# A change to a kernel

A Trainium2 kernel in raw Bass. Each change is traced through the code before it is run; then its result is given, and at the end why.

## The inputs

The reference program's inputs, by name, type and shape:

~~~text
x: float32 [16, 128, 256]
ctx_2048: float32 [16, 128, 256]
g_xattn: float32 [2]
g_ffn: float32 [2]
L0_xattn_Wq: float32 [128, 128]
L0_xattn_bq: float32 [128]
L0_xattn_Wk: float32 [128, 128]
L0_xattn_bk: float32 [128]
L0_xattn_Wv: float32 [128, 128]
L0_xattn_bv: float32 [128]
L0_xattn_Wo: float32 [128, 128]
L0_xattn_bo: float32 [128]
L0_ffn_gate_w: float32 [32, 256]
L0_ffn_bias_corr: float32 [32]
L0_ffn_up_w: float32 [32, 128, 256]
L0_ffn_down_w: float32 [32, 256, 128]
L0_ffn_shared_up_w: float32 [512, 256]
L0_ffn_shared_down_w: float32 [256, 512]
L1_xattn_gamma: float32 []
L1_ffn_gate_w: float32 [8, 256]
L1_ffn_expert_gate: float32 [8, 176, 256]
L1_ffn_expert_up: float32 [8, 176, 256]
L1_ffn_expert_down: float32 [8, 256, 176]
L1_ffn_shared_gate: float32 [352, 256]
L1_ffn_shared_up: float32 [352, 256]
L1_ffn_shared_down: float32 [256, 352]
~~~

## The kernel

This version passes the check below. Parts that the changes do not touch are left out, as marked.

~~~python
from contextlib import ExitStack
import numpy as np
import concourse.bass as bass
from concourse import mybir
F32 = mybir.dt.float32
BF16 = mybir.dt.bfloat16
U32 = mybir.dt.uint32
I32 = mybir.dt.int32
ALU = mybir.AluOpType
ACT = mybir.ActivationFunctionType
AX = mybir.AxisListType
P = 128
NB, C, T = 16, 128, 256
E0, H0, CAP, K0 = 32, 128, 128, 4
HS = 512
E1, I1, ISH = 8, 176, 352
EPS = 1e-5
U = 4
GB = 4
NGRP = NB // GB
N_ENGINES = 5
K1 = 2
NT = NB * C * K1 // P + E1 - 1
# ... lines 24 to 30 stand in the diff
TERMS = ((0, 0), (1, 0), (2, 0), (0, 1), (1, 1), (0, 2))
class Waits:
    def __init__(self, engine):
        self.engine = engine
        self.passed = {}
    def wait_ge(self, sem, value):
        if value > self.passed.get(sem.name, 0):
# ... lines 38 to 44 stand in the diff
        self.K = P // self.tiles
        self.scale = float(R) ** -0.5
        one = lambda what: sem(f"{name}_{what}")
        slots = lambda what, n: [sem(f"{name}_{what}{k}") for k in range(n)]
        self.stat, self.ve, self.xn, self.max, self.rr, self.on, self.x = (
            one(w) for w in ("stat", "ve", "xn", "max", "rr", "on", "x"))
        self.rs, self.res1, self.res2 = (one(w) for w in ("rs", "res1", "res2"))
        self.kc, self.cut0, self.cut1, self.va, self.mt, self.exp, self.oe = (
            one(w) for w in ("kc", "cut0", "cut1", "va", "mt", "exp", "oe"))
        self.sc, self.vt, self.mtT, self.st, self.pv, self.rb, self.pm = (
            one(w) for w in ("sc", "vt", "mtT", "st", "pv", "rb", "pm"))
        self.n0 = NB if before else 0
        if before:
            self.ldc, self.sp, self.mrow = before.ldc, before.sp, before.mrow
            self.den, self.num, self.rT = before.den, before.num, before.rT
        else:
            self.ldc, self.sp, self.mrow = slots("ldc", U), slots("sp", 2), slots("mrow", 2)
            self.den, self.num, self.rT = (one(w) for w in ("den", "num", "rT"))
        if self.first:
# ... lines 64 to 73 stand in the diff
    def ahead(self, t, k):
        n = self.H * t + k + self.lead
        head = n % self.H
        return n // self.H, head ^ 1 if self.tiles == 2 else head, n
    def row_of_max(self, k):
        return 8 * (k % self.tiles) + k // self.tiles
def within(b):
    return 0 <= b < NB
def part_of(m, k):
    return m[:, k, :, :]
def attention_sp(e, w, A, M, loads):
    H, NQ = A.H, A.NQ
    for t in A.steps():
        b0, b1, b2, b4, b5 = t + 4, t + 3, t + 1, t - 1, t - 2
        if within(b0):
            w.wait_ge(A.vt, b0 - U + 1)
            if A.first:
                w.wait_ge(A.kp, b0 - U + 1)
            else:
                w.wait_ge(A.kc, b0 - U + 1)
            e.dma_start(M["Cb"][b0 % U][:, :], M["ctx_d"][:, b0, :]).then_inc(A.ldc[b0 % U], 16)
        def reciprocals():
            w.wait_ge(A.rr, b5 + 1)
            w.wait_ge(A.rb, b5 - 1)
            e.dma_start(M["rT"][b5 % 2][0:H, :], M["rdn"][:, 0:2 * H]).then_inc(A.rT, 16)
# ... lines 99 to 110 left out
        if within(b4):
            w.wait_ge(A.oe, (NQ // 2) * (b4 + 1))
            w.wait_ge(A.rr, b4)
            e.dma_start(M["dn"][:, 0:2 * H], M["OS"][1:98:32, 0:NQ, :]).then_inc(A.den, 16)
            w.wait_ge(A.pm, b4 - 1)
            e.dma_start(M["on"][b4 % 2][:, :], M["OS"][0:P:NQ, 0:NQ, :]).then_inc(A.num, 16)
        if within(b2):
            w.wait_ge(A.mt, b2 + 1)
            w.wait_ge(A.st, A.NP * (b2 - U + 1))
            e.dma_start(M["QS"][b2 % U][A.K - 1:P:A.K, :, 0, :], M["mxT"][b2 % 2][0:H, :]).then_inc(A.mrow[b2 % 2], 16)
            if b2 > 0:
                loads(e, w, b2 - 1)
        elif t >= NB - 1:
            loads(e, w, t)
# ... lines 125 to 131 stand in the diff
            w.wait_ge(A.yb, bx + 1)
            e.tensor_tensor(M["X"][:, bx, :], M["X"][:, bx, :], M["rd"][:, :], ALU.add).then_inc(A.x, 1)
        if within(bn):
            w.wait_ge(A.ve, bn + 1)
            w.wait_ge(A.xn, bn - 1)
            e.tensor_tensor(M["rs"][bn % 2][:, :], M["ve"][bn % 2][:, :], M["mhalf"][:, :], ALU.pow).then_inc(A.rs, 1)
            if A.first:
                w.wait_ge(A.rs, bn + 1)
                w.wait_ge(A.kp, bn)
                e.tensor_scalar(M["Xn"][:, :], M["X"][:, bn, :], M["mv"][bn % 2][:, 0:1], M["rs"][bn % 2][:, 0:1],
                                ALU.subtract, ALU.mult).then_inc(A.xn, 1)
        if within(b0) and A.first:
# ... lines 144 to 166 stand in the diff
            e.tensor_tensor(part_of(S, 2), Q[:, :, :], part_of(S, 1), ALU.subtract).then_inc(A.res2, 1)
def attention_act(e, w, A, M):
    H, NQ, NP, M1 = A.H, A.NQ, A.NP, M["M1"]
    def rows_out(b):
        w.wait_ge(A.mtT, b + 1)
        w.wait_ge(A.mrow[b % 2], 16 * ((A.n0 + b) // 2))
        e.activation(M["mxT"][b % 2][0:H, :], M1[0:H, 256:512], ACT.Copy).then_inc(A.mt, 1)
    def values_out(b, half):
        w.wait_ge(A.pv, NQ * b + 2 * half + 2)
        w.wait_ge(A.den, 16 * (A.n0 + b))
        w.wait_ge(A.num, 16 * (A.n0 + b))
        e.activation(M["OS"][:, 2 * half:2 * half + 2, :], M["O"][:, :].rearrange("p (g t) -> p g t", g=2),
                     ACT.Copy).then_inc(A.oe, 1)
    def exponentials(b, m):
        pair = NP * b + m
        w.wait_ge(A.st, pair + 1)
        w.wait_ge(A.pv, pair // 2 - 1)
        e.activation(M["PX"][pair % 4][:, :], M["ST"][pair % 2][:, :], ACT.Exp, scale=A.scale).then_inc(A.exp, 1)
    for t in A.steps():
        b0, b2, b3, b4, b6 = t + 4, t + 1, t, t - 1, t - 3
        Q, S = M["QKc"][b0 % 2], M["QKs"][b0 % 2]
        if A.first and within(b6):
            w.wait_ge(A.pm, b6 + 1)
            w.wait_ge(A.x, b6)
            e.activation(M["rd"][:, :], M1[:, 0:256], ACT.Identity,
                         bias=M["bog"][:, 0:1], scale=M["tg"][:, 0:1]).then_inc(A.yb, 1)
        for m in range(NP):
            if within(b3):
                exponentials(b3, m)
            if A.first:
                if m == 0 and within(b0):
# ... lines 198 to 200 left out
                    e.activation(Q[:, 1, :], M1[:, 256:512], ACT.Identity, bias=M["bk"][:, 0:1]).then_inc(A.kc, 1)
# ... lines 202 to 205 left out
                if m == 5 and within(b3):
                    values_out(b3, 0)
            else:
                if m == 0 and within(b0):
# ... lines 210 to 244 stand in the diff
            row, g = A.where(kc)
            QS = QSs[c % U][row:row + A.K - 2, g, :, :]
# ... lines 247 to 250 left out
        def for_exponential(a):
            row, g = A.where(k)
# ... lines 253 to 270 left out
    def values(b, quad, *halves):
        w.wait_ge(A.va, b + 1)
        n = NQ * b + quad
        w.wait_ge(A.oe, n // 2)
        w.wait_ge(A.exp, NP * b + 2 * quad + 2)
        for a in halves:
            for u in range(4):
                pair = NP * b + 2 * quad + u // 2
                got = e.matmul(M["O"][32 * u:32 * u + 32, 256 * (quad % 2):256 * (quad % 2) + 256],
                               M["VA"][b % 2][:, a, 4 * quad + u, :],
                               M["PX"][pair % 4][:, 512 * (u % 2) + 256 * a:512 * (u % 2) + 256 * a + 256],
                               start=(a == 0), stop=(a == 1))
        if a == 1:
            got.then_inc(A.pv, 1)
    def keys_of(b):
# ... lines 286 to 292 stand in the diff
                got = e.matmul(M1[:, 128 * a:128 * a + 128], keys, M["Wv"][:, :], start=True, stop=True)
# ... lines 294 to 328 stand in the diff
                if k == 1 and within(b0):
                    projections(b0)
                if k in (2, 3) and within(b4):
                    values(b4, 3, k - 2)
# ... lines 333 to 336 left out
                if k == 9 and within(b2):
                    context(b2)
                if k == 12 and within(b5):
                    denominators(b5)
# ... lines 341 to 358 stand in the diff
        w.wait_ge(M["w_x"], 16)
# ... lines 360 to 366 stand in the diff
        e.bn_aggr(M["mv"][b % 2][:, :], M["st6"][b % 2][:, :]).then_inc(A.stat, 1)
        w.wait_ge(A.stat, 2 * b + 2)
        w.wait_ge(A.rs, b - 1)
        e.tensor_scalar(M["ve"][b % 2][:, :], M["mv"][b % 2][:, 1:2], EPS, None, ALU.add).then_inc(A.ve, 1)
    def maximum(t, k):
        b, head, n = A.ahead(t, k)
        if within(b):
            w.wait_ge(A.sc, n + 1)
            w.wait_ge(A.mtT, b - 1)
            e.tensor_reduce(M["mx"][b % 2][:, :, A.row_of_max(head)], M["S"][n % 2][:, :].rearrange("p (a s) -> p a s", a=2),
# ... lines 377 to 386 stand in the diff
        e.reciprocal(M["rdn"][:, 0:2 * H], M["dn"][:, 0:2 * H]).then_inc(A.rr, 1)
    def normalized(b):
        w.wait_ge(A.num, 16 * (A.n0 + b + 1))
# ... lines 390 to 396 stand in the diff
            if A.first:
                if k == 0 and within(bn):
                    statistics(bn)
                if k == 0 and within(b5):
                    reciprocals(b5)
                if k == 10 and within(b2):
                    w.wait_ge(A.vt, b2 + 1)
                    w.wait_ge(A.pv, NQ * (b2 - 1))
# ... lines 405 to 408 left out
                    got.then_inc(A.va, 1)
                if k == 13 and within(b5):
                    normalized(b5)
            else:
                if k == 0:
                    if within(bn):
# ... lines 415 to 445 stand in the diff
def up_chunk(n):
    return n // 4, n % 4
def ffn0_sp(e, w, G, A, M, d):
    w.wait_ge(A.st, A.NP * NB)
    for x in range(EARLY, PLACES):
        e.dma_start(M["EW"][x], M["ew_d"][x, :, :]).then_inc(G.late, 16)
# ... lines 452 to 458 stand in the diff
        if x + PLACES < E0:
            w.wait_ge(G.ed, x + 1)
# ... lines 461 to 466 left out
        for got in holes(e, M, d, n):
# ... lines 468 to 471 left out
def ffn0_pool(e, w, G, M):
    for g in range(NGRP):
        w.wait_ge(G.bn, 3 * g + 3)
# ... lines 475 to 487 stand in the diff
        for b in range(GB):
            n = GB * g + b
            w.wait_ge(G.xn, n + 1)
# ... lines 491 to 520 left out
    def places():
        w.wait_ge(G.dve, G.at["S4"])
# ... lines 523 to 527 left out
    def table(q):
        w.wait_ge(G.dve, G.at["OH", q])
# ... lines 530 to 541 left out
    w.wait_ge(A.oe, A.NQ // 2 * NB)
    w.wait_ge(A.yb, NB)
# ... lines 544 to 559 left out
    w.wait_ge(M["w_e"], 16 * EARLY)
# ... lines 561 to 567 stand in the diff
                                  M["ident"][:, :])
            got.then_inc(G.et, 1)
# ... lines 570 to 581 left out
        if 0 <= y < E0:
            w.wait_ge(G.es, y + 1)
            w.wait_ge(G.xs, NB)
            w.wait_ge(G.ey, y - 1)
            e.matmul(BK[5 + y % 2][:, 0:T], M["EH"][y % 2], M["EW"][y % PLACES][:, 256:512],
                     start=True, stop=True).then_inc(G.ed, 1)
def ffn0_act(e, w, G, M):
    BK = M["BK"]
    def relu_squared(*chunks):
        for n in chunks:
# ... lines 592 to 594 left out
            w.wait_ge(G.dn, GB * ((n - 6) // 4 + 1))
# ... lines 596 to 598 left out
    def copied_out(g):
        w.wait_ge(G.row, 16 * NGRP)
        for n in range(GB * g, GB * g + GB):
            w.wait_ge(G.dn, n + 1)
            e.activation(M["XN"][:, n, :], BK[5 + n % 2][:, 0:256], ACT.Copy, scale=M["tg"][:, 1:2]).then_inc(G.xs, 1)
    for g in range(NGRP):
        w.wait_ge(G.tp, g + 1)
        for a in range(2):
            e.activation(M["XT0"][:, a, 512 * g:512 * g + 512], BK[3 * (g % 2) + a], ACT.Copy).then_inc(G.xt, 1)
# ... lines 608 to 617 left out
    for x in range(E0 + 1):
        if x < E0:
            w.wait_ge(G.et, x + 1)
            w.wait_ge(G.eu, x - 1)
            e.activation(M["XeT"][x % 2][:, :], BK[x % 2][:, 0:T], ACT.Copy).then_inc(G.ex, 1)
# ... lines 623 to 627 left out
def route_dve(e, w, G, M):
    Gr, K, N = 8, K0, NB * K0
    sc, sb, t = M["sc"], M["scb"][:, :, 0:E0], M["rt"]
    done = [0]
    def step(got):
        got.then_inc(G.dve, 1)
        done[0] += 1
        w.wait_ge(G.dve, done[0])
# ... lines 636 to 665 left out
        got = e.max(M["MV"][:, b, :], sb[:, b, :])
# ... lines 667 to 669 left out
        got = e.match_replace(M["mr"][:, b, :], M["MV"][:, b, :], M["scb"][:, b, :], -TOP)
# ... lines 671 to 673 left out
    A = Ah[:, E0:E0 + NB * E0]
# ... lines 675 to 678 left out
    G.at["S4"] = done[0]
    ae, key, wd = M["ae"], M["key"], M["wd"]
    e.tensor_tensor(by_expert(ae), by_expert(A), experts(M["eb"][:, :]), ALU.mult)
    step(e.tensor_tensor(wd, sc[:, :, :], by_expert(A), ALU.mult))
# ... lines 683 to 688 stand in the diff
        got = e.max(M["K8"][:, b, :], key[:, b, :])
    step(got)
    ki, ci, ei = M["ki"], M["ci"], M["ei"]
    step(e.tensor_copy(ki, M["K8"][:, :, 0:K]))
# ... lines 693 to 696 left out
    R, RR, OH = M["R"], M["RR"], M["OC"]
    step(e.tensor_tensor(R, numbers, each(ei, E0), ALU.is_equal))
    e.tensor_scalar(RR[:, :, 0, :], R, M["pcol"][:, 0:1], None, ALU.mult)
    of_batch = lambda m: m.rearrange("p (b k) e -> p b k e", k=K)
    batch = M["iota"][:, 0:NB].unsqueeze(2).unsqueeze(3).to_broadcast([P, NB, K, E0])
    e.tensor_tensor(of_batch(RR[:, :, 1, :]), of_batch(R), batch, ALU.mult)
    at = M["iota"][:, 0:CAP].unsqueeze(1).to_broadcast([P, 16, CAP])
    for q in range(4):
        step(e.tensor_tensor(OH[:, 16 * q:16 * q + 16, :], at, each(ci, CAP)[:, 16 * q:16 * q + 16, :], ALU.is_equal))
        G.at["OH", q] = done[0]
    tab = M["BK"][7]
    w.wait_ge(G.tab, 4)
# ... lines 709 to 725 stand in the diff
        for b in range(GB * g, GB * g + GB):
            w.wait_ge(A.x, b + 1)
            got = e.bn_stats(M["f6"][:, b, :], M["X"][:, b, :])
# ... lines 729 to 734 left out
        e.tensor_scalar(M["fve"][:, GB * g:GB * g + GB], mv[:, GB * g:GB * g + GB, 1], EPS, None, ALU.add).then_inc(G.bn, 1)
    def normed_rows(g):
        w.wait_ge(G.rs, g + 1)
# ... lines 738 to 744 stand in the diff
    e.memset(M["scb"][:, :, E0:E0 + K0], TOP)
    e.memset(M["onesh"][:, :], 1.0)
    e.tensor_copy(M["beforeh"][:, :], M["before"][:, :])
# ... lines 748 to 755 left out
    def shared_added(g):
        w.wait_ge(G.xs, GB * g + GB)
        x, y = (M[m][:, GB * g:GB * g + GB, :].rearrange("p b t -> p (b t)") for m in ("X", "XN"))
        e.tensor_tensor(x, x, y, ALU.add).then_inc(G.xa, 1)
    for g in range(NGRP - 1):
        shared_added(g)
    for x in range(E0 + 1):
        if x == E0 // 2:
            shared_added(NGRP - 1)
        if x < E0:
            h = M["EH"][x % 2]
            w.wait_ge(G.er, x + 1)
            e.tensor_tensor(h, h, h, ALU.mult).then_inc(G.es, 1)
        y = x - 1
# ... lines 770 to 776 stand in the diff
        self.bn, self.rs, self.xn, self.tp, self.xt, self.lg = (one(w) for w in ("bn", "rs", "xn", "tp", "xt", "lg"))
        self.dve, self.sm, self.ex, self.pos, self.scat = (one(w) for w in ("dve", "sm", "ex", "pos", "scat"))
        self.gate, self.up, self.si, self.hu, self.fd, self.fx = (one(w) for w in ("gate", "up", "si", "hu", "fd", "fx"))
        self.ldx, self.sty, self.base = X.sty, [one(f"sty{u}") for u in range(4)], 16 * E0 // 4
        self.th, self.ht, self.ey, self.di, self.dj = (one(w) for w in ("th", "ht", "ey", "di", "dj"))
        self.ldy = self.ldx + [one(f"ldy{u}") for u in range(4)]
        self.ldy_from = [self.base + 16 * len(range(u, NT, 4)) for u in range(4)] + [0] * 4
        self.x, self.st = one("x"), one("st")
        self.at = {}
# ... lines 786 to 793 left out
def ffn1_pe(e, w, G, M):
    BK, XN, XT = M["BK"], M["XN1"], M["XT1"]
    def transposed(g):
        for b in range(GB):
            n = GB * g + b
            w.wait_ge(G.xn, n + 1)
# ... lines 800 to 834 left out
    def counts():
        w.wait_ge(G.dve, G.at["C"])
# ... lines 837 to 856 left out
    w.wait_ge(G.dve, G.at["ET"])
# ... lines 858 to 861 left out
    for i in range(NT + 3):
# ... lines 863 to 886 left out
        if 0 <= j < NT:
            w.wait_ge(G.ht, j + 1)
            w.wait_ge(G.fx, NB)
            w.wait_ge(G.ey, j - 1)
# ... lines 891 to 894 left out
def ffn1_act(e, w, G, M):
    BK = M["BK"]
    for g in range(NGRP):
        w.wait_ge(G.tp, g + 1)
        for a in range(2):
            e.activation(M["XT1"][:, a, 512 * g:512 * g + 512], BK[3 * (g % 2) + a][:, :], ACT.Copy).then_inc(G.xt, 1)
    w.wait_ge(G.sm, 1)
    e.activation(flat(M["pr"]), flat(M["lc"]), ACT.Exp).then_inc(G.ex, 1)
    for g in range(NGRP):
        for k, (lo, size) in enumerate(SHARED):
            n = len(SHARED) * g + k
            w.wait_ge(G.gate, n + 1)
            w.wait_ge(G.fd, GB * (g - 1))
            e.activation(M["HS"][0:size, hidden_slot(g, k), :], shared_banks(M, n)[0][0:size, :], ACT.Silu).then_inc(G.si, 1)
    for i in range(NT + 3):
        if i < NT:
            w.wait_ge(G.tp, NGRP + i + 1)
            w.wait_ge(G.up, N_SHARED + i - 1)
            e.activation(M["XeT1"][i % 2][:, :], BK[2 * (i % 2)][:, 0:T], ACT.Copy).then_inc(G.xt, 1)
# ... lines 914 to 919 left out
        if 0 <= j < NT:
            w.wait_ge(G.fd, NB + j + 1)
            w.wait_ge(G.sty[j % 4], 16 * (j // 4))
            e.activation(M["YE"][j % 4][:, :], BK[1 if j % 2 else 7][:, 0:T], ACT.Copy).then_inc(G.ey, 1)
def ffn1_pool(e, w, G, M):
    for g in range(NGRP):
# ... lines 926 to 932 stand in the diff
        for k in range(K1):
            e.indirect_dma_start(
                out=M["xe1_d"], out_offset=bass.IndirectOffsetOnAxis(ap=M["SI1"][:, b, k:k + 1], axis=0),
                in_=M["XN1"][:, b, :], in_offset=None, bounds_check=NT * P - 1, oob_is_err=False).then_inc(G.scat, 16)
    for i in range(NT):
        w.wait_ge(G.dj, i + 1)
        w.wait_ge(G.ey, i + 1)
# ... lines 940 to 943 left out
def route1_steps(e, w, G, M):
    p, lc, rk, OH, A, Cn = M["pr"], M["lc"], M["rk"], M["OH"], M["A1"], M["C1"]
    s, ps, tl, io = M["s1"], M["ps"], M["tl"], M["iota"]
    b0, b1 = M["R1"]
    done = [0]
    def step(got):
        got.then_inc(G.dve, 1)
        done[0] += 1
    def last():
        w.wait_ge(G.dve, done[0])
    by8 = lambda m: m.unsqueeze(2).to_broadcast([P, NB, E1])
    pairs = lambda m: m[:, 0:NB * E1 * E1].rearrange("p (b g h) -> p b g h", g=E1, h=E1)
    rows = lambda m, n, k: m[:, 0:n * k].rearrange("p (x h) -> p x h", h=k)
# ... lines 957 to 962 left out
    step(e.tensor_copy(flat(lc), M["BK"][2][:, 0:NB * E1]))
# ... lines 964 to 968 left out
    e.tensor_tensor(lc[:, :, :], lc[:, :, :], by8(s[:, 0, :]), ALU.subtract).then_inc(G.sm, 1)
# ... lines 970 to 1016 left out
    step(e.tensor_copy(ps[:, :, :].rearrange("p b e -> p (b e)"), M["BK"][0][:, 0:NB * E1 + E1]))
# ... lines 1018 to 1034 left out
    step(e.scalar_tensor_tensor(out=lc[:, :, :], in0=tl[:, 1, :].unsqueeze(1).to_broadcast([P, NB, E1]), scalar=float(P),
                                in1=ps[:, 0:NB, :], op0=ALU.mult, op1=ALU.add))
# ... lines 1037 to 1071 left out
    step(e.tensor_scalar(s[:, 2, :], s[:, 2, :], M["tg"][:, 3:4], None, ALU.mult))
# ... lines 1073 to 1077 left out
def ffn1_dve(e, w, G, M):
    BK, mv = M["BK"], M["fmv"]
# ... lines 1080 to 1101 left out
    def shared_added(n):
        xb = M["X"][:, n, :]
        w.wait_ge(G.fd, n + 1)
        e.scalar_tensor_tensor(out=xb, in0=BK[1 if n % 2 else 7][:, 0:256], scalar=M["tg"][:, 3:4], in1=xb,
                               op0=ALU.mult, op1=ALU.add).then_inc(G.fx, 1)
# ... lines 1107 to 1112 left out
    steps = route1_steps(e, w, G, M)
# ... lines 1114 to 1127 left out
    for i in range(NT + 3):
        if i < NT:
            x, u = M["XE1"][i % 4], i % 4
            w.wait_ge(G.ldx[u], G.base + 16 * (i // 4 + 1))
            e.scalar_tensor_tensor(out=M["df"][:, u:u + 1], in0=x[:, T + 1:T + 2], scalar=M["ETf"][:, i:i + 1],
                                   in1=x[:, T:T + 1], op0=ALU.not_equal, op1=ALU.subtract).then_inc(G.di, 1)
        j = i - 1
        if 0 <= j < NT:
# ... lines 1136 to 1138 left out
            e.tensor_tensor(h, BK[3 + 2 * (j % 2)][:, I1:2 * I1], h, ALU.mult).then_inc(G.hu, 1)
            w.wait_ge(G.di, j + 1)
            w.wait_ge(G.sty[u], 16 * (j // 4))
            e.tensor_scalar(M["DI"][:, u:u + 1], M["df"][:, u:u + 1], FAR, None, ALU.add).then_inc(G.dj, 1)
        j = i - 2
        if 0 <= j < NT:
            w.wait_ge(G.th, j + 1)
            w.wait_ge(G.fd, NB + j - 1)
            e.tensor_copy(M["HT1"][j % 2][0:HALF, :], BK[4 + 2 * (j % 2)][0:HALF, 0:T]).then_inc(G.ht, 1)
    for n in range(NB):
        xb, y = M["X"][:, n, :], M["YT"][n // 8][:, 512 * (n % 8):512 * (n % 8) + 512]
        w.wait_ge(G.ldy[n // 2], G.ldy_from[n // 2] + 16)
        w.wait_ge(G.dve, G.at["w"])
        e.scalar_tensor_tensor(out=xb, in0=y[:, 0:T], scalar=M["w1"][:, n, 0:1], in1=xb,
                               op0=ALU.mult, op1=ALU.add).then_inc(G.x, 1)
        w.wait_ge(G.x, 2 * n + 1)
        e.scalar_tensor_tensor(out=xb, in0=y[:, T:2 * T], scalar=M["w1"][:, n, 1:2], in1=xb,
                               op0=ALU.mult, op1=ALU.add).then_inc(G.x, 1)
def ffn1_sp(e, w, G, M, out):
    w.wait_ge(G.scat, 16 * NB * K1)
    w.wait_ge(G.dve, G.at["w"])
# ... lines 1160 to 1170 left out
    for n in range(NB // 2):
        w.wait_ge(G.x, 4 * n + 4)
        e.dma_start(out[:, 2 * n:2 * n + 2, :], M["X"][:, 2 * n:2 * n + 2, :]).then_inc(G.st, 16)
# ... lines 1174 to 1177 left out
def allocate(nc, ctx, d):
    sb = lambda name, shape, dt=F32: ctx.enter_context(nc.sbuf_tensor(name, shape, dt))
    M = {}
    M["X"] = sb("X", [P, NB, T])
    for nm in ("Wq", "Wk", "Wv", "Wo", "bv", "ident", "perm", "before", "ones"):
        M[nm] = sb(nm, [P, P])
    for nm in ("bq", "bk", "bo", "bog", "mhalf"):
        M[nm] = sb(nm, [P, 1])
    M["dn"] = sb("dn", [P, 32])
    M["rdn"] = sb("rdn", [P, 32])
    M["tg"] = sb("tg", [P, 4])
# ... lines 1189 to 1193 left out
        M[nm] = [sb(f"{nm}{n}", shape, dt) for n in range(2)]
# ... lines 1195 to 1198 left out
    PXs = sb("PX", [P, 4, 1024])
# ... lines 1200 to 1211 left out
    at = 1664
    for nm, n, dt in (("K8", 8, F32), ("ki", K0, I32), ("ci", K0, I32), ("ei", K0, I32), ("wt", K0, F32), ("cf", K0, F32)):
        M[nm], at = route[:, at:at + NB * n].bitcast(dt).rearrange("p (b k) -> p b k", b=NB), at + NB * n
    M["TIf"], M["val"] = route[:, 3136:3168], route[:, 3200:3264].rearrange("p (b k) -> p b k", b=NB)
    M["ae"], M["key"] = route[:, 2112:2624], route[:, 2624:3136].rearrange("p (b e) -> p b e", b=NB)
    M["R"] = route[:, 2112:3136].bitcast(BF16).rearrange("p (n e) -> p n e", e=E0)
# ... lines 1218 to 1231 stand in the diff
                          ("pr", [P, NB, E1], F32), ("s1", [P, 3, NB], F32), ("w1", [P, NB, K1], F32),
                          ("thr", [P, NB], F32), ("tl", [P, 3, E1], F32), ("sl", [P, NB, K1], F32),
                          ("SI1", [P, NB, K1], U32), ("ETf", [P, NT], F32), ("ETi", [P, NT], I32),
                          ("df", [P, 4], F32), ("DI", [P, 4], U32)):
        M[nm] = sb(nm, shape, dt)
# ... lines 1237 to 1254 left out
    at = 4 * ROW
    for nm, n in (("lc", NB), ("rk", NB), ("A1", NB), ("C1", NB + 1), ("ps", NB + 1), ("OH", NB * K1)):
        M[nm], at = M["big1"][:, at:at + n * E1].rearrange("p (b e) -> p b e", e=E1), at + n * E1
    M["OH"] = M["OH"].rearrange("p (b k) e -> p b k e", k=K1)
# ... lines 1259 to 1266 stand in the diff
    S, ST = [ps("S0"), ps("S1")], [ps(f"ST{n}", 1024) for n in range(2)]
    M["S"], M["ST"], M["O"], M["M1"] = S, ST, ps("O"), ps("M1")
# ... lines 1269 to 1287 left out
def build(nc, d, out):
    with ExitStack() as ctx:
        M = allocate(nc, ctx, d)
        sem = lambda name: ctx.enter_context(nc.semaphore("s_" + name))
        for nm in ("w_x", "w_x2", "w_w", "w_g", "w_f0", "w_s0", "w_f1", "w_z", "w_e"):
            M[nm] = sem(nm)
        M["n_w"], M["n_f0"], M["n_s0"], M["n_f1"] = (16 * len(x) for x in (FIRST_LOADS, FFN0_LOADS, SHARED_LOADS, FFN1_LOADS + E1 * EXPERT_LOADS))
# ... lines 1295 to 1302 stand in the diff
            e.drain().then_inc(stage, 1)
            w.wait_ge(stage, N_ENGINES * n)
        def early_loads(e, w, n):
            if n < ZEROS:
# ... lines 1307 to 1312 stand in the diff
                signal, nm = LATER_LOADS[n]
# ... lines 1314 to 1318 left out
        def sp_program(e):
            w = Waits(e)
            e.dma_start(M["X"][:, 0:U, :], x_in[:, 0:U, :]).then_inc(M["w_x"], 16)
            e.dma_start(M["graw"][:, :], d["graw"].to_broadcast([P, 5])).then_inc(M["w_g"], 16)
# ... lines 1323 to 1338 left out
        def act_program(e):
# ... lines 1340 to 1343 left out
            e.dma_start(M["X"][:, U:NB, :], x_in[:, U:NB, :]).then_inc(M["w_x2"], 16)
            w.wait_ge(M["w_g"], 16)
            e.activation(M["tg"][:, :], M["graw"][:, 0:4], ACT.Tanh).then_inc(gates, 1)
# ... lines 1347 to 1364 left out
        def dve_program(e):
# ... lines 1366 to 1369 left out
            e.memset(M["zero"], 0.0).then_inc(filled, 1)
# ... lines 1371 to 1373 left out
            e.tensor_tensor(M["tg"][:, 2:3], M["tg"][:, 2:3], M["graw"][:, 4:5], ALU.mult).then_inc(gamma, 1)
            w.wait_ge(M["w_w"], M["n_w"])
            e.tensor_tensor(M["bog"][:, :], M["bo"][:, :], M["tg"][:, 0:1], ALU.mult).then_inc(gamma, 1)
# ... lines 1377 to 1396 left out
def layout(inp):
# ... lines 1398 to 1410 left out
    for nm, G, R in (("hbL0", 4, 8), ("hbL1", 2, 16)):
# ... lines 1412 to 1418 left out
    halves = lambda w: w.T.reshape(2, 128, -1).transpose(1, 0, 2)
# ... lines 1420 to 1446 left out
    got = r.results[0]["out"]
# ... lines 1448 to 1450 left out
~~~

## The check

Each version is built for the chip and then run in the instruction-level simulator with its race detector on. The run must end, and the outputs must be finite and agree with the reference within bounds. A version can fail by a data race, a semaphore race, a deadlock, NaN or inf, wrong values, a read of memory that it has not written, or a refusal by the build. The simulator fills memory that was never written with NaN and refuses most reads of bytes that still belong to an earlier tile.

## Change 1, to the kernel above

~~~diff
--- before.py
+++ after.py
@@ -24,7 +24,8 @@
 ROW = T + 2
 FAR = 65536.0
 HALF = I1 // 2
-GATHERS = 8
+ROW0 = T + E0
+GATHERS = 12
 ZEROS = NT // 3
 EARLY, PLACES = 18, 27
 TOP = 1e30
@@ -38,7 +39,7 @@
             self.engine.wait_ge(sem, value)
             self.passed[sem.name] = value
 class Layer:
-    def __init__(self, name, H, R, sem, before=None):
+    def __init__(self, name, H, R, sem, before=None, gathers=None):
         self.name, self.first, self.H, self.R = name, name == "L0", H, R
         self.NQ, self.NP = H // 4, H // 2
         self.tiles = H // 8
@@ -64,10 +65,10 @@
             self.kp, self.yb = one("kp"), one("yb")
         else:
             self.ca = one("ca")
-            self.ga = slots("ga", 2)
-        self.lead = H + 12 if self.first else H + H // 2
+            self.ga, self.ga0 = gathers, 16 * E0 // 8
+        self.lead = H + 12 if self.first else H + 6
     def steps(self):
-        return range(-5, NB + 3) if self.first else range(-6, NB + 2)
+        return range(-5 if self.first else -6, NB + 3)
     def where(self, k):
         u = k % self.tiles
         return self.K * u, k // self.tiles
@@ -125,7 +126,7 @@
 def attention_pool(e, w, A, M):
     H = A.H
     for t in A.steps():
-        b0, b7 = t + 4, t + 6
+        b0, b7 = t + 4, t + 8
         bn, bx = (t + 5, t - 3) if A.first else (b0, -1)
         Q, S = M["QKc"][b0 % 2], M["QKs"][b0 % 2]
         if within(bx):
@@ -144,23 +145,30 @@
             w.wait_ge(A.sp[b0 % 2], 96 * ((A.n0 + b0) // 2))
             w.wait_ge(A.kc, b0 + 1)
             e.tensor_copy(part_of(S, 0), Q[:, :, :]).then_inc(A.cut0, 1)
-        gathers = range(K0) if not A.first and within(b7) else range(0)
-        def gather(k):
-            w.wait_ge(A.ca, K0 * (b7 - 2) + k + 1)
-            e.indirect_dma_start(
-                out=M["GA"][K0 * (b7 % 2) + k], out_offset=None, in_=M["ye_d"],
-                in_offset=bass.IndirectOffsetOnAxis(ap=M["GI"][:, b7, k:k + 1], axis=0),
-                bounds_check=E0 * CAP - 1, oob_is_err=False).then_inc(A.ga[b7 % 2], 16)
-        for k in gathers[0:2]:
-            gather(k)
+        def gathered(b, k):
+            w.wait_ge(A.ga[b % 4], A.ga0 + 16 * (K0 * (b // 4) + (k if b >= 2 else 0)))
+            rows = bass.IndirectOffsetOnAxis(ap=M["GI"][:, b, k:k + 1], axis=0)
+            if b < 2:
+                got = e.indirect_dma_start(out=M["GA"][K0 * b + k], out_offset=None, in_=M["ye_d"], in_offset=rows,
+                                           bounds_check=E0 * CAP, oob_is_err=False)
+            else:
+                got = e.indirect_dma_start(out=M["X"][:, b, :], out_offset=None, in_=M["ye_d"], in_offset=rows,
+                                           bounds_check=E0 * CAP, oob_is_err=True, compute_op=ALU.add)
+            got.then_inc(A.ga[b % 4], 16)
+        if not A.first and t < -4:
+            for k in range(K0):
+                gathered(t + 6, k)
+        steps = [(b7 - k, k) for k in range(K0) if not A.first and b7 - k >= 2 and within(b7 - k)]
+        for b, k in steps[0:2]:
+            gathered(b, k)
         if within(b0):
             w.wait_ge(A.cut0, b0 + 1)
             e.tensor_tensor(Q[:, :, :], Q[:, :, :], part_of(S, 0), ALU.subtract).then_inc(A.res1, 1)
             if A.first:
                 w.wait_ge(A.res1, b0 + 1)
                 e.tensor_copy(part_of(S, 1), Q[:, :, :]).then_inc(A.cut1, 1)
-        for k in gathers[2:4]:
-            gather(k)
+        for b, k in steps[2:4]:
+            gathered(b, k)
         if within(b0):
             w.wait_ge(A.cut1, b0 + 1)
             w.wait_ge(A.res1, b0 + 1)
@@ -210,35 +218,30 @@
                     w.wait_ge(A.ldc[b0 % U], 16 * ((A.n0 + b0) // U + 1))
                     w.wait_ge(A.res2, b0 - 1)
                     e.activation(Q[:, 1, :], M["Cb"][b0 % U][:, :], ACT.Copy).then_inc(A.kc, 1)
-                if m == 1:
+                if m == 1 and within(b4):
+                    values_out(b4, 0)
+                if m == 2:
+                    if within(b2):
+                        rows_out(b2)
                     if within(b0):
                         w.wait_ge(A.xn, b0 + 1)
                         w.wait_ge(A.kc, b0 + 1)
                         w.wait_ge(A.sp[b0 % 2], 96 * ((A.n0 + b0) // 2))
                         e.activation(part_of(S, 0), Q[:, :, :], ACT.Copy).then_inc(A.cut0, 1)
-                    if within(b4):
-                        values_out(b4, 0)
-                    if within(b2):
-                        w.wait_ge(A.vt, b2 + 1)
-                        w.wait_ge(A.pv, NQ * (b2 - 1))
-                        for a in range(2):
-                            got = e.activation(M["VA"][b2 % 2][:, a, 0:H, 0:32:NQ],
-                                               M1[:, 128 * a:128 * a + 128].rearrange("p (r k) -> p k r", k=H), ACT.Copy)
-                        got.then_inc(A.va, 1)
-                if m == 2 and within(b2):
-                    rows_out(b2)
                 if m == 3 and within(b0):
                     w.wait_ge(A.res1, b0 + 1)
                     e.activation(part_of(S, 1), Q[:, :, :], ACT.Copy).then_inc(A.cut1, 1)
 def attention_pe(e, w, A, M):
     H, NQ, NP = A.H, A.NQ, A.NP
     M1, QSs = M["M1"], M["QS"]
-    free = [None, 0]
-    def bank():
-        if free[0] is not None:
-            w.wait_ge(free[0], free[1])
-    def freed_by(sem, value):
-        free[:] = sem, value
+    free = {}
+    def bank(*halves):
+        for half in halves:
+            if half in free:
+                w.wait_ge(*free[half])
+    def freed_by(sem, value, *halves):
+        for half in halves:
+            free[half] = sem, value
     def scores(t, k):
         c, kc, n = A.ahead(t, k)
         def for_maximum(a):
@@ -286,7 +289,7 @@
         w.wait_ge(A.ldc[b % U], 16 * ((A.n0 + b) // U + 1))
     def context(b):
         keys_of(b)
-        bank()
+        bank(0)
         for a in range(2):
             keys = M["Cb"][b % U][:, 128 * a:128 * a + 128]
             if A.first:
@@ -294,35 +297,35 @@
             else:
                 got = e.transpose(M1[:, 128 * a:128 * a + 128], keys, M["ident"][:, :])
         got.then_inc(A.vt, 1)
-        freed_by(A.va, b + 1)
+        freed_by(A.va, b + 1, 0)
     def projections(b):
         w.wait_ge(A.xn, b + 1)
         w.wait_ge(M["w_w"], M["n_w"])
-        bank()
+        bank(0, 1)
         e.matmul(M1[:, 0:256], M["Wq"][:, :], M["Xn"][:, :], start=True, stop=True)
         keys_of(b)
         e.matmul(M1[:, 256:512], M["Wk"][:, :], M["Cb"][b % U][:, :], start=True, stop=True).then_inc(A.kp, 1)
-        freed_by(A.kc, b + 1)
+        freed_by(A.kc, b + 1, 0, 1)
     def maxima(b):
         w.wait_ge(A.max, H * (b + 1))
-        bank()
+        bank(1)
         for a in range(2):
             got = e.transpose(M1[0:H, 256 + 128 * a:384 + 128 * a], M["mx"][b % 2][:, a, 0:H], M["ident"][:, :])
         got.then_inc(A.mtT, 1)
-        freed_by(A.mt, b + 1)
+        freed_by(A.mt, b + 1, 1)
     def denominators(b):
         w.wait_ge(A.rT, 16 * (A.n0 + b + 1))
-        bank()
+        bank(1)
         e.matmul(M1[:, 256:512], M["hb" + A.name][0:H, :], M["rT"][b % 2][0:H, :], start=True, stop=True).then_inc(A.rb, 1)
-        freed_by(A.on, b + 1)
+        freed_by(A.on, b + 1, 1)
     def output(b):
         w.wait_ge(A.on, b + 1)
-        bank()
+        bank(0)
         e.matmul(M1[:, 0:256], M["Wo" if A.first else "perm"][:, :], M["on"][b % 2][:, :],
                  start=True, stop=True).then_inc(A.pm, 1)
-        freed_by(A.yb if A.first else A.x, b + 1)
+        freed_by(A.yb if A.first else A.x, b + 1, 0)
     for t in A.steps():
-        b0, b2, b3, b4, b5 = t + 4, t + 1, t, t - 1, t - 2
+        b0, b2, b3, b4, b5, b6 = t + 4, t + 1, t, t - 1, t - 2, t - 3
         for k in range(H):
             scores(t, k)
             if A.first:
@@ -341,18 +344,18 @@
                 if k == 15 and within(b5):
                     output(b5)
             else:
-                if k == 1 and within(b2):
+                if k == 0 and within(b6):
+                    output(b6)
+                if k in (2, 3) and within(b4):
+                    values(b4, 1, k - 2)
+                if k == 3 and within(b2):
+                    maxima(b2)
+                if k == 4 and within(b2):
                     context(b2)
-                if k == 5 and within(b2):
-                    maxima(b2)
                 if k == 6 and within(b5):
                     denominators(b5)
-                if k == 7 and within(b5):
-                    output(b5)
-                if k == 1 and within(b4):
-                    values(b4, 1, 0, 1)
-                if k == 5 and within(b3):
-                    values(b3, 0, 0, 1)
+                if k in (6, 7) and within(b3):
+                    values(b3, 0, k - 6)
 def attention_dve(e, w, A, M):
     H, NQ, M1 = A.H, A.NQ, M["M1"]
     def statistics(b):
@@ -360,7 +363,10 @@
         if b >= U:
             w.wait_ge(M["w_x2"], 16)
         if not A.first:
-            w.wait_ge(A.ca, K0 * (b + 1))
+            if b < 2:
+                w.wait_ge(A.ca, K0 * (b + 1))
+            else:
+                w.wait_ge(A.ga[b % 4], A.ga0 + 16 * K0 * (b // 4 + 1))
         e.bn_stats(M["st6"][b % 2][:, :], M["X"][:, b, :]).then_inc(A.stat, 1)
         w.wait_ge(A.stat, 2 * b + 1)
         w.wait_ge(A.xn, b - 1)
@@ -377,10 +383,9 @@
                             AX.X, ALU.max, negate=True).then_inc(A.max, 1)
     def gathered(b, k):
         xb = M["X"][:, b, :]
-        w.wait_ge(A.ga[b % 2], 16 * K0 * (b // 2 + 1))
+        w.wait_ge(A.ga[b], A.ga0 + 16 * K0)
         w.wait_ge(A.ca, K0 * b + k)
-        e.scalar_tensor_tensor(out=xb, in0=M["GA"][K0 * (b % 2) + k], scalar=M["wr"][:, b, k:k + 1], in1=xb,
-                               op0=ALU.mult, op1=ALU.add).then_inc(A.ca, 1)
+        e.tensor_tensor(xb, xb, M["GA"][K0 * b + k], ALU.add).then_inc(A.ca, 1)
     def reciprocals(b):
         w.wait_ge(A.den, 16 * (A.n0 + b + 1))
         w.wait_ge(A.rT, 16 * (A.n0 + b))
@@ -390,7 +395,7 @@
         w.wait_ge(A.rb, b + 1)
         e.tensor_tensor(M["on"][b % 2][:, :], M1[:, 256:512], M["on"][b % 2][:, :], ALU.mult).then_inc(A.on, 1)
     for t in A.steps():
-        b0, b2, b5, b6 = t + 4, t + 1, t - 2, t + 5
+        b0, b2, b5, b6, b7 = t + 4, t + 1, t - 2, t - 3, t + 5
         bn = t + 5 if A.first else b0
         for k in range(H):
             maximum(t, k)
@@ -415,31 +420,39 @@
                         statistics(bn)
                     if within(b5):
                         reciprocals(b5)
-                if k == 1 and within(b0):
+                if k == 1 and within(b6):
+                    xb = M["X"][:, b6, :]
+                    w.wait_ge(A.pm, b6 + 1)
+                    e.scalar_tensor_tensor(out=xb, in0=M1[:, 0:256], scalar=M["tg"][:, 2:3], in1=xb,
+                                           op0=ALU.mult, op1=ALU.add).then_inc(A.x, 1)
+                if k == 2 and within(b0):
                     w.wait_ge(A.rs, b0 + 1)
                     w.wait_ge(A.res2, b0 - 1)
                     e.tensor_scalar(M["QKc"][b0 % 2][:, 0, :], M["X"][:, b0, :], M["mv"][b0 % 2][:, 0:1],
                                     M["rs"][b0 % 2][:, 0:1], ALU.subtract, ALU.mult).then_inc(A.xn, 1)
-                if 2 <= k < 6 and within(b6):
-                    gathered(b6, k - 2)
-                if k == 6 and within(b5):
+                if k == 5 and within(b2):
+                    w.wait_ge(A.vt, b2 + 1)
+                    w.wait_ge(A.pv, NQ * (b2 - 1))
+                    for a in range(2):
+                        got = e.tensor_copy(M["VA"][b2 % 2][:, a, 0:H, 0:32:NQ],
+                                            M1[:, 128 * a:128 * a + 128].rearrange("p (r k) -> p k r", k=H))
+                    got.then_inc(A.va, 1)
+                if 2 <= k < 6 and 0 <= b7 < 2:
+                    gathered(b7, k - 2)
+                if k == 7 and within(b5):
                     normalized(b5)
-                if k == 7 and within(b5):
-                    xb = M["X"][:, b5, :]
-                    w.wait_ge(A.pm, b5 + 1)
-                    e.scalar_tensor_tensor(out=xb, in0=M1[:, 0:256], scalar=M["tg"][:, 2:3], in1=xb,
-                                           op0=ALU.mult, op1=ALU.add).then_inc(A.x, 1)
 class Routed:
     def __init__(self, sem):
         one = lambda what: sem(f"f0_{what}")
         self.bn, self.rs, self.xn, self.row, self.tp, self.xt, self.lg, self.sig = (
             one(w) for w in ("bn", "rs", "xn", "row", "tp", "xt", "lg", "sig"))
+        self.wrow = one("wrow")
         self.dve, self.pos, self.tab = (one(w) for w in ("dve", "pos", "tab"))
         self.up, self.relu, self.sq, self.dn, self.xs, self.xa = (one(w) for w in ("up", "relu", "sq", "dn", "xs", "xa"))
         self.et, self.ex, self.eu, self.er, self.es, self.ed, self.ey = (
             one(w) for w in ("et", "ex", "eu", "er", "es", "ed", "ey"))
         self.sty = [one(f"sty{u}") for u in range(4)]
-        self.ga = [one(f"ga{u}") for u in range(GATHERS)]
+        self.ga = [one(f"ga{u}") for u in range(8)]
         self.late = one("late")
         self.again = [one(f"again{u}") for u in range(E0 - PLACES)]
         self.at = {}
@@ -452,7 +465,9 @@
     rows = M["xn_d"].rearrange("(b p) t -> p b t", p=P)
     for g in range(NGRP):
         w.wait_ge(G.xn, GB * g + GB)
-        e.dma_start(rows[:, GB * g:GB * g + GB, :], M["XN"][:, GB * g:GB * g + GB, :]).then_inc(G.row, 16)
+        e.dma_start(rows[:, GB * g:GB * g + GB, 0:T], M["XN"][:, GB * g:GB * g + GB, :]).then_inc(G.row, 16)
+    w.wait_ge(G.dve, G.at["wd"])
+    e.dma_start(rows[:, :, T:ROW0], M["wd"]).then_inc(G.wrow, 16)
     for x in range(E0):
         w.wait_ge(G.ey, x + 1)
         e.dma_start(M["ye_d"][CAP * x:CAP * x + CAP, :], M["YE"][x % 4]).then_inc(G.sty[x % 4], 16)
@@ -475,13 +490,15 @@
         e.tensor_tensor(M["frs"][:, GB * g:GB * g + GB], M["fve"][:, GB * g:GB * g + GB], M["mhalf4"][:, :],
                         ALU.pow).then_inc(G.rs, 1)
     w.wait_ge(G.row, 16 * NGRP)
+    w.wait_ge(G.wrow, 16)
     w.wait_ge(G.dve, G.at["TI"])
     for x in range(E0):
-        w.wait_ge(G.et, x - GATHERS + 1)
+        w.wait_ge(G.ey, x - GATHERS + 1)
+        w.wait_ge(G.et, x - 7)
         e.indirect_dma_start(
             out=M["GX"][x % GATHERS], out_offset=None, in_=M["xn_d"],
             in_offset=bass.IndirectOffsetOnAxis(ap=M["TI"][:, x:x + 1], axis=0),
-            bounds_check=NB * C - 1, oob_is_err=False).then_inc(G.ga[x % GATHERS], 16)
+            bounds_check=NB * C - 1, oob_is_err=False).then_inc(G.ga[x % 8], 16)
 def ffn0_pe(e, w, G, A, M):
     BK, XT = M["BK"], M["XT0"]
     def transposed(g):
@@ -561,7 +578,7 @@
     w.wait_ge(G.late, 16 * (PLACES - EARLY))
     for x in range(E0 + 2):
         if x < E0:
-            w.wait_ge(G.ga[x % GATHERS], 16 * (x // GATHERS + 1))
+            w.wait_ge(G.ga[x % 8], 16 * (x // 8 + 1))
             w.wait_ge(G.ex, x - 1)
             for a in range(2):
                 got = e.transpose(BK[x % 2][:, 128 * a:128 * a + 128], M["GX"][x % GATHERS][:, 128 * a:128 * a + 128],
@@ -683,6 +700,9 @@
     step(e.tensor_reduce(M["ws"][:, :], wd, AX.X, ALU.add))
     step(e.tensor_scalar(M["ws"][:, :], M["ws"][:, :], 1e-20, None, ALU.add))
     step(e.reciprocal(M["ws"][:, :], M["ws"][:, :]))
+    step(e.tensor_scalar(M["ws"][:, :], M["ws"][:, :], M["tg"][:, 1:2], 2.5, ALU.mult, ALU.mult))
+    step(e.tensor_tensor(wd, wd, M["ws"][:, :].unsqueeze(2).to_broadcast([P, NB, E0]), ALU.mult))
+    G.at["wd"] = done[0]
     w.wait_ge(G.pos, 1)
     step(e.scalar_tensor_tensor(out=flat(key), in0=M["BK"][0], scalar=float(CAP), in1=ae, op0=ALU.min, op1=ALU.add))
     for b in range(NB):
@@ -709,17 +729,13 @@
     step(e.tensor_scalar(M["TIf"][:, :], tab[:, E0:2 * E0], float(C), None, ALU.mult))
     step(e.tensor_tensor(M["TI"][:, :], M["TIf"][:, :], tab[:, 0:E0], ALU.add))
     G.at["TI"] = done[0]
-    wt, val = M["wt"], M["val"]
-    step(e.tensor_scalar(M["cf"], ci, float(CAP - 1), None, ALU.min))
-    step(e.tensor_scalar(val, ci, float(CAP), None, ALU.is_lt))
-    step(e.tensor_scalar(wt, ei, float(CAP), -float(CAP), ALU.mult, ALU.add))
-    step(e.tensor_tensor(M["GI"][:, :, :], wt, M["cf"], ALU.add))
-    RW = M["RW"]
-    step(e.tensor_tensor(RW, of_batch(R), wd.unsqueeze(2).to_broadcast([P, NB, K, E0]), ALU.mult))
-    step(e.tensor_reduce(wt, RW, AX.X, ALU.add))
-    step(e.tensor_tensor(wt, wt, M["ws"][:, :].unsqueeze(2).to_broadcast([P, NB, K]), ALU.mult))
-    step(e.tensor_tensor(wt, wt, val, ALU.mult))
-    step(e.tensor_scalar(M["wr"][:, :, :], wt, M["tg"][:, 1:2], 2.5, ALU.mult, ALU.mult))
+    wt, val, cf = M["wt"], M["val"], M["cf"]
+    e.tensor_scalar(val, ci, float(CAP), 2.0 * E0 * CAP, ALU.is_ge, ALU.mult)
+    e.tensor_scalar(cf, ci, float(CAP), None, ALU.subtract)
+    step(e.tensor_scalar(wt, ei, float(CAP), None, ALU.mult))
+    step(e.tensor_tensor(wt, wt, cf, ALU.add))
+    step(e.tensor_tensor(wt, wt, val, ALU.add))
+    step(e.tensor_scalar(M["GI"][:, :, :], wt, float(E0 * CAP), None, ALU.min))
 def ffn0_dve(e, w, G, A, M):
     BK, mv = M["BK"], M["fmv"]
     def statistics(g):
@@ -738,7 +754,7 @@
         for b in range(GB * g, GB * g + GB):
             e.tensor_scalar(M["XN"][:, b, :], M["X"][:, b, :], mv[:, b, 0:1], M["frs"][:, b:b + 1],
                             ALU.subtract, ALU.mult).then_inc(G.xn, 1)
-    w.wait_ge(M["w_z"], 16 * ZEROS)
+    w.wait_ge(M["w_z"], 16 * ZEROS + 16)
     w.wait_ge(M["w_f0"], M["n_f0"])
     e.memset(M["Ah"][:, 0:E0], 0.0)
     e.memset(M["S2"][:, 0:2 * E0], 0.0)
@@ -770,7 +786,8 @@
         if 0 <= y < E0:
             w.wait_ge(G.ed, y + 1)
             w.wait_ge(G.sty[y % 4], 16 * (y // 4))
-            e.tensor_copy(M["YE"][y % 4], BK[5 + y % 2][:, 0:T]).then_inc(G.ey, 1)
+            e.tensor_scalar(M["YE"][y % 4], BK[5 + y % 2][:, 0:T], M["GX"][y % GATHERS][:, T + y:T + y + 1], None,
+                            ALU.mult).then_inc(G.ey, 1)
 class Sparse:
     def __init__(self, sem, X):
         one = lambda what: sem(f"f1_{what}")
@@ -926,7 +943,7 @@
         w.wait_ge(G.bn, 3 * g + 3)
         e.tensor_tensor(M["frs"][:, GB * g:GB * g + GB], M["fve"][:, GB * g:GB * g + GB], M["mhalf4"][:, :],
                         ALU.pow).then_inc(G.rs, 1)
-    w.wait_ge(M["w_z"], 16 * ZEROS)
+    w.wait_ge(M["w_z"], 16 * ZEROS + 16)
     w.wait_ge(G.dve, G.at["SI"])
     w.wait_ge(G.xn, NB)
     for b in range(NB):
@@ -1218,14 +1235,13 @@
     M["Ah"], M["S2"], M["S4"] = (route[:, lo:hi].bitcast(BF16) for lo, hi in ((3136, 3408), (3408, 3696), (3696, 3952)))
     M["MV"] = route[:, 3952:4080].rearrange("p (b e) -> p b e", b=NB)
     M["RR"] = OS[:, :, :].rearrange("p a t -> p (a t)").bitcast(BF16).rearrange("p (n v e) -> p n v e", v=2, e=E0)
-    M["RW"] = OS[:, :, :].rearrange("p a t -> p (a t)").rearrange("p (b k e) -> p b k e", b=NB, e=E0)
     M["OC"] = PXs[:, :, :].rearrange("p a c -> p (a c)").bitcast(BF16).rearrange("p (n c) -> p n c", c=CAP)
-    M["GX"] = [PXs[:, n // 4, T * (n % 4):T * (n % 4) + T] for n in range(GATHERS)]
+    M["GX"] = [PXs[:, :, :].rearrange("p a c -> p (a c)")[:, ROW0 * n:ROW0 * n + ROW0] for n in range(GATHERS)]
     for nm, shape, dt in (("mhalf4", [P, GB], F32), ("GW", [P, 2, E0], F32),
                           ("SU", [P, 2, HS], F32), ("SD", [P, 4, T], F32), ("RL", [P, 4, 512], F32), ("lt", [P, 8, 8], F32),
                           ("bc", [P, E0], F32), ("iota", [P, N_IOTA], F32), ("GI", [P, NB, K0], U32), ("TI", [P, E0], U32),
                           ("pcol", [P, 1], F32), ("beforeh", [P, P], BF16), ("onesh", [P, P], BF16), ("eb", [P, E0], F32),
-                          ("ws", [P, NB], F32), ("wr", [P, NB, K0], F32), ("GW1", [P, 2, E1], F32),
+                          ("ws", [P, NB], F32), ("GW1", [P, 2, E1], F32),
                           ("SG", [P, 2, ISH], F32), ("SP", [P, 2, ISH], F32), ("SDn", [P, 3, T], F32),
                           ("EGU", [P, E1, 2, 2 * I1], F32), ("EDs", [P, E1, 2, T], F32), ("tok", [P, NB], F32),
                           ("f6", [P, NB, 6], F32), ("fmv", [P, NB, 2], F32), ("fve", [P, NB], F32), ("frs", [P, NB], F32),
@@ -1259,8 +1275,8 @@
     M["XeT1"], M["H1"], M["HT1"] = M["Cb"][0:2], [M["Xn"], M["rd"]], M["on"]
     M["xe1_d"] = nc.dram_tensor("xe1", [NT * P, ROW], F32, kind="Internal").ap()
     M["yt_d"] = nc.dram_tensor("yt", [NB * C * K1, T], F32, kind="Internal").ap()
-    M["xn_d"] = nc.dram_tensor("xn", [NB * C, T], F32, kind="Internal").ap()
-    M["ye_d"] = nc.dram_tensor("ye", [E0 * CAP, T], F32, kind="Internal").ap()
+    M["xn_d"] = nc.dram_tensor("xn", [NB * C, ROW0], F32, kind="Internal").ap()
+    M["ye_d"] = nc.dram_tensor("ye", [E0 * CAP + 1, T], F32, kind="Internal").ap()
     M["ew_d"] = d["ew"]
     M["ctx_d"] = d["ctx"].rearrange("b c t -> c b t")
     ps = lambda name, width=512: ctx.enter_context(nc.psum_tensor(name, [P, width], F32))
@@ -1295,8 +1311,8 @@
         hole, filled, gates, gamma = (sem(nm) for nm in ("hole", "filled", "gates", "gamma"))
         stage = sem("stage")
         L0 = Layer("L0", 16, 8, sem)
-        L1 = Layer("L1", 8, 16, sem, L0)
         X = Routed(sem)
+        L1 = Layer("L1", 8, 16, sem, L0, X.ga)
         G1 = Sparse(sem, X)
         x_in, o_out = d["x"].rearrange("b c t -> c b t"), out.rearrange("b c t -> c b t")
         def all_done(e, w, n):
@@ -1307,6 +1323,8 @@
                 w.wait_ge(filled, 1)
                 e.dma_start(M["xe1_d"].rearrange("(p r) t -> p r t", p=P)[:, 3 * n:3 * n + 3, :],
                             M["zero"].unsqueeze(1).to_broadcast([P, 3, ROW])).then_inc(M["w_z"], 16)
+            if n == ZEROS:
+                e.dma_start(M["ye_d"][E0 * CAP:E0 * CAP + 1, :], M["zero"][0:1, 0:T]).then_inc(M["w_z"], 16)
             if n < EARLY:
                 e.dma_start(M["EW"][n], M["ew_d"][n, :, :]).then_inc(M["w_e"], 16)
             if n < len(LATER_LOADS):
~~~

### Trace

1. Diff, in order.
 - Constants: `ROW0 = T + E0` = 288, `GATHERS = 12`.
 - Layer: L1 takes `X.ga`, `ga0` = 64; L1 lead 12 to 14; L1 steps -6..18.
 - Pool: L1 gathers go to GA for b < 2, and are accumulated into `X[b]` for b >= 2.
 - ACT: the VA copy leaves, `rows_out` and cut0 move to m == 2.
 - PE: `bank`/`freed_by` track two halves of M1; the L1 order changes.
 - DVE: statistics waits on ga; the X update moves to b6; the VA copy arrives.
 - FFN0: `wrow`, wider `xn_d`, 12 GX slots, YE scaled from GX, wd normalized, new GI, zero row in `ye_d`, `w_z` + 16.
 - Allocation: RW and wr go; semaphore owners are reordered.

2. GX space. 12 * 288 = 3456 words, within PX's 4096. The slot wait `G.ey, x - GATHERS + 1` gives ey >= 1 at x = 12, so expert 0 has been scaled. Semaphores repeat every 8: `G.et, x - 7` gives et >= 1 at x = 8, and that transpose had waited for ga[0] >= 16. At x = 31, ga[7] reaches 64. Each value has one source of increments.

3. Are the weight columns in `xn_d` ready? SP waits `G.at["wd"]`, then increments wrow; Pool waits wrow >= 16 before the gathers. wd is scaled by `ws * tg * 2.5` beforehand. The old code read wd after TI, so nothing up to there destroys it. `ffn1_sp` already uses a DVE `at` value, which implies DVE is traced before SP. Column T + y holds expert y's weight; the multiply sees it after ed, which follows ga.

4. GI. A valid slot gives `ei*128 + ci - 128`, the old formula. With ci >= 128, 8192 is added and min gives 4096, the extra row. `ye_d` has 4097 rows and the bounds check is 4096. ZEROS = 39 // 3 = 13; L0 loads run n = 0..14, then 15..18, so n = 13 occurs. w_z totals 14 * 16 = 224 = `16 * ZEROS + 16`.

5. Accumulating gathers. Pool at t = -6 issues (0, all k) and (2,0); t = -5 issues (1, all k), (3,0), (2,1); t = -3 issues (5,0), (4,1), (3,2), (2,3). For (2,k) the wait is ga[2] >= 64 + 16k; for (6,0) at t = -2 it is 128. Every add therefore follows the previous add's full count, as the Trainium skill's DMA page demands for accumulates on the same bytes. b = 15, k = 3 is at t = 10. `statistics(15)` at t = 11 waits ga[3] >= 64 + 64*4 = 320, the full total.

6. b = 0 and 1. DVE adds at t = -5 and -4; statistics at t = -4 needs ca >= 4 and at t = -3 needs 8. Both are reached. The stage lines ordering FFN0's X writes before L1 are left out.

7. L1 deadlock by hand at a middle t. `maximum` for batch t+1 ends at 8t'+k = 8b-7, so t' = b-1, k = 1; `maxima` at k = 3 has its input. `output(t-3)` at k = 0 needs normalized(t-3), DVE step t-1, k = 7. `values(t-1,1)` at k = 2, 3 needs exp through 4t, from the previous step. ACT m = 1 needs pv = 2t from k = 3. `values(t,0)` at k = 6 needs oe >= t and exp >= 4t+2, both available. No cycle appears. The last output is b6 = 15 at t = 18, inside the range.

8. Split value accumulation. a = 0 starts at k = 2 and a = 1 stops at k = 3, with no other start on O in between. The four u values are on separate quadrants. `on[(t-1)%2]` is reloaded after pm >= t-2, so output(t-3) has read it.

9. M1 halves. `ps("M1")` has width 512 fp32, one 2 KiB bank. Bytes of each half are guarded: context waits `A.x` in L1, output waits va, denominators waits mt. Is the other half's access also ordered?
 L0: context ends at PE k = 9; DVE copies VA from `M1[:, 0:256]` after `maximum(t, 10)`. PE k = 12 `denominators(b5)` now does `bank(1)`, which holds mt, and writes `M1[:, 256:512]`. The old single `free` would have held va here. The removed wait is the va wait.

10. Does another wait restore it? rT comes from SP after rr (DVE k = 0). Reuse of the two S tiles can force at most the maximum at k = 10 before PE's k = 12 score, and the VA copy is issued after that maximum. The score lines themselves are left out. `values` waits va for an older batch. No printed line closes it.

11. L1 has the same shape. DVE k = 5 copies VA from the lower half; PE k = 6 denominators waits rT and mt only. ACT's `rows_out` at m = 2, after st for pair 2 (PE k = 5), reads `M1[0:H, 256:512]` while DVE may read the lower half on the same partitions. PE's context write against `rows_out` is closed, since st at k = 5 follows context. The DVE read against PE's write, and ACT's read against DVE's, stay open.

12. The Trainium skill's PSUM page says two engines on one bank and quadrant at once raise a collision, disjoint columns and read-read pairs included, and asks for guards by bank. The accesses share no bytes, so a detector comparing bytes alone would be silent; one working by bank reports the pair.

13. Weighing: DMA accounting, indices, capacity and progress all close. The open fault is the unordered use of M1's two halves, met first in L0 at the va copy against denominators. The forecast is a PSUM bank conflict, with real doubt over whether the check works by bank or by byte.

Verdict before the run: it fails with a data race (chance of passing: 47 in 100).

### Result

The version failed with a data race.

~~~text
PsumBankConflict: PSUM bank conflict (core 0): PE WRITE(M1) and the earlier Activation READ(M1) both use PSUM bank 7, partitions 0-31, and nothing orders them: the earlier instruction is Activation instruction #19 and engine PE is only synchronized with Activation instructions through #18.
Prior Instruction I-4632 : ACT Activation wait:S[s_L0_mtT]>=1 out=[dt.bfloat16@mxT0_set:[[256, 16], [1, 256]]] in=[dt.float32@M1_set+256:[[512, 16], [1, 256]], 0, 1, 0] func=ActivationFunctionType.Copy  update:S[s_L0_mt]++1
Current Instruction I-6264 :  PE Matmult out=[dt.float32@M1_set:[[512, 128], [1, 128]]] in=[dt.float32@Wv_set:[[128, 128], [1, 128]], dt.float32@Cb_set:[[1024, 128], [1, 128]]] start_tensor_calc=True stop_tensor_calc=True tile_size=(128, 128) tile_position=(0, 0) 
Prior Instruction Traceback:
  File 
~~~

## Trying a fix

Step 9's per-half guard is the fault, on another pair: context(0), writing M1 with Wv, does bank(0), so nothing waits for s_L0_mt; Activation #19, rows_out(0) after mtT>=1, may read bank 7. Every write must await both halves; L1's context then moves to k == 5 (traceback cut).

~~~diff
--- before.py
+++ after.py
@@ -237,5 +237,5 @@
     free = {}
     def bank(*halves):
-        for half in halves:
+        for half in (0, 1):
             if half in free:
                 w.wait_ge(*free[half])
@@ -351,5 +351,5 @@
                 if k == 3 and within(b2):
                     maxima(b2)
-                if k == 4 and within(b2):
+                if k == 5 and within(b2):
                     context(b2)
                 if k == 6 and within(b5):
~~~

Each M1 write now follows every earlier reader; L0 regains its old waits, and the pairs of steps 10 and 11 close as well. The new risk is deadlock in L1: context waits for mt, ACT's m == 2 needs st from PE's k == 5 scores, hence the move; DVE's copy at k == 5 and denominators at k == 6 then follow. Lines left out, the accumulating gathers and later stages remain unproven, yet a pass is likelier than not. Chance of passing: 73 in 100.

The patched version passed the check.

The run confirms that the order it checks now holds throughout and that no deadlock followed; the patched version was not run on a chip. The patch cures the fault, as both halves share one bank. It gives up the two halves' independent waits, so the `halves` passed to `bank` are idle. The move to `k == 5`, not tested alone, leans on left-out score lines for where st rises.

## Why change 1 failed

The rule is in the message and in the Trainium skill's PSUM page: two engines in one bank and quadrant at once collide even at disjoint columns, with error status and mostly wrong data for the reader. Before the change, the single `free` made L0's `context` wait `A.mt >= b + 1`; the L0 call of `maxima` that sets this stands in left-out lines. A chip run whose accesses overlap would be harmed (not run).

The trace in hindsight. The forecast of a failure was right, and steps 9 and 12 decided it: per-half guards on one bank. The pair named was not the reported one.

Step 1's "`rows_out` and cut0 move to m == 2" is false for `rows_out`: it already stood at m == 2, and only cut0 moves. Step 13's "met first in L0 at the va copy against denominators" is false: `context(0)` meets `rows_out(0)` at t = -1, while `denominators(0)` comes at t = 2. Step 9 looked only at the lost va wait and omits the mt wait lost before `context`.

Step 11's "PE's context write against `rows_out` is closed" fails at L1's t = -1: b3 = -1 skips the exponentials, so no st wait stands before `rows_out(0)`.

The doubt over bank or byte is settled: the check goes by bank and partitions. The failing run did not report the pairs of steps 9 and 11; in the patched version the wait on both halves orders them. Step 10 leaned on left-out score lines.

To carry over. When one PSUM bank's guard is split by column range, list, before each access to the bank, reads included, every other engine's pending access to either half in the same quadrants, and check the first trips, where waits from absent batches vanish.
